# Reordering of the SP queue's x/side input loads in the opening periods of the batch pipeline

A Trainium2 kernel in raw Bass, reviewed for correctness before it was run.

## The reference

~~~python
import numpy as np
import jax
import jax.numpy as jnp
def _softmax(x, axis=-1):
    return jax.nn.softmax(x, axis=axis)
def _gelu(x):
    return jax.nn.gelu(x, approximate=True)
def _silu(x):
    return jax.nn.silu(x)
def _sigmoid(x):
    return jax.nn.sigmoid(x)
def _layernorm(x, axis=-1, eps=1e-05):
    m = jnp.mean(x, axis=axis, keepdims=True)
    v = jnp.var(x, axis=axis, keepdims=True)
    return (x - m) / jnp.sqrt(v + eps)
def _scatter_add(tgt, idx, src, axis=0):
    return tgt.at[idx].add(src)
def _segment_sum(src, seg, n):
    return jax.ops.segment_sum(src, seg, n)
kernel_name = 'mk_cond_resid_d2_seqx_r4_6cd693'
def setup_inputs(seed: int=0):
    np.random.seed(seed)
    _w = jnp.asarray
    def _rec_inputs():
        import jax
        import jax.numpy as jnp
        _rk = jax.random.key(seed)
        x = 7.22e-05 + 1 * jax.random.normal(jax.random.fold_in(_rk, 1), (8, 256, 256), jnp.float32)
        _lenS = 256 - jax.random.randint(jax.random.fold_in(_rk, 7), (8,), 0, max(1, 256 // 4) + 1, jnp.int32)
        _lenS2 = 256 - jax.random.randint(jax.random.fold_in(_rk, 8), (8,), 0, max(1, 256 // 4) + 1, jnp.int32)
        fside_BxSxS_0 = 4.13588e-05 + 0.999923 * jax.random.normal(jax.random.fold_in(_rk, 11), (8, 256, 256), jnp.float32)
        itok_B_18_1004 = jax.random.randint(jax.random.fold_in(_rk, 12), (8,), 18, 1005, jnp.int32)
        itok_B_0_2 = jax.random.randint(jax.random.fold_in(_rk, 13), (8,), 0, 3, jnp.int32)
        return (x, fside_BxSxS_0, itok_B_18_1004, itok_B_0_2)
    x, fside_BxSxS_0, itok_B_18_1004, itok_B_0_2 = _rec_inputs()
    def _L0_cond_setup():
        import jax, jax.numpy as jnp
        import numpy as np
        B, L1, L2, DIN, DOUT, H = (8, 256, 256, 256, 256, 16)
        DH = DOUT // H
        SCALE = 1.0 / np.sqrt(DH).astype(np.float32)
        key = jax.random.key(seed)
        ks = jax.random.split(key, 13)
        s = 0.02
        return {'seq1': jax.random.normal(ks[0], (B, L1, DIN), jnp.float32), 'seq2': jax.random.normal(ks[1], (B, L2, DIN), jnp.float32), 'seq_len1': jax.random.randint(ks[2], (B,), 1, L1 + 1, jnp.int32), 'Wq': jax.random.normal(ks[3], (DIN, DOUT), jnp.float32) * s, 'bq': jnp.zeros((DOUT,), jnp.float32), 'Wk': jax.random.normal(ks[4], (DIN, DOUT), jnp.float32) * s, 'bk': jnp.zeros((DOUT,), jnp.float32), 'Wv': jax.random.normal(ks[5], (DIN, DOUT), jnp.float32) * s, 'bv': jnp.zeros((DOUT,), jnp.float32), 'Wo': jax.random.normal(ks[6], (DOUT, DOUT), jnp.float32) * s, 'bo': jnp.zeros((DOUT,), jnp.float32), 'b_prev': jax.random.normal(ks[7], (1, 1, DIN), jnp.float32) * s, 'b_self': jax.random.normal(ks[8], (1, 1, DIN), jnp.float32) * s}
    _L0_cond_all = _L0_cond_setup()
    _L0_cond_in = {k: v for k, v in _L0_cond_all.items() if k in ('Wq', 'bq', 'Wk', 'bk', 'Wv', 'bv', 'Wo', 'bo', 'b_prev', 'b_self')}
    del _L0_cond_all
    def _L1_cond_setup():
        import jax, jax.numpy as jnp
        import numpy as np
        NEG_INF = -1e+30
        key = jax.random.key(seed)
        k1, k2, k3, k4, k5 = jax.random.split(key, 5)
        B, S, D, A = (16, 256, 256, 64)
        hidden = jax.random.normal(k1, (B, S, D), dtype=jnp.float32)
        W1 = jax.random.normal(k2, (D, A), dtype=jnp.float32) / np.sqrt(D)
        b1 = jax.random.normal(k3, (A,), dtype=jnp.float32) * 0.01
        v = jax.random.normal(k4, (A,), dtype=jnp.float32) / np.sqrt(A)
        prompt_type_ids = jax.random.randint(k5, (B,), 0, 3, dtype=jnp.int32)
        return {'hidden': hidden, 'W1': W1, 'b1': b1, 'v': v, 'prompt_type_ids': prompt_type_ids}
    _L1_cond_all = _L1_cond_setup()
    _L1_cond_in = {k: v for k, v in _L1_cond_all.items() if k in ('W1', 'b1', 'v')}
    del _L1_cond_all
    return {'x': x, 'fside_BxSxS_0': fside_BxSxS_0, 'itok_B_18_1004': itok_B_18_1004, 'itok_B_0_2': itok_B_0_2, 'L0_cond_Wq': _L0_cond_in['Wq'], 'L0_cond_bq': _L0_cond_in['bq'], 'L0_cond_Wk': _L0_cond_in['Wk'], 'L0_cond_bk': _L0_cond_in['bk'], 'L0_cond_Wv': _L0_cond_in['Wv'], 'L0_cond_bv': _L0_cond_in['bv'], 'L0_cond_Wo': _L0_cond_in['Wo'], 'L0_cond_bo': _L0_cond_in['bo'], 'L0_cond_b_prev': _L0_cond_in['b_prev'], 'L0_cond_b_self': _L0_cond_in['b_self'], 'L1_cond_W1': _L1_cond_in['W1'], 'L1_cond_b1': _L1_cond_in['b1'], 'L1_cond_v': _L1_cond_in['v']}
def reference(x, fside_BxSxS_0, itok_B_18_1004, itok_B_0_2, L0_cond_Wq, L0_cond_bq, L0_cond_Wk, L0_cond_bk, L0_cond_Wv, L0_cond_bv, L0_cond_Wo, L0_cond_bo, L0_cond_b_prev, L0_cond_b_self, L1_cond_W1, L1_cond_b1, L1_cond_v):
    import jax
    import jax.numpy as jnp
    def _L0_cond_ref(seq1, seq2, seq_len1, Wq, bq, Wk, bk, Wv, bv, Wo, bo, b_prev, b_self):
        import jax, jax.numpy as jnp
        import numpy as np
        B, L1, L2, DIN, DOUT, H = (8, 256, 256, 256, 256, 16)
        DH = DOUT // H
        SCALE = 1.0 / np.sqrt(DH).astype(np.float32)
        b, l1, _ = seq1.shape
        l2 = seq2.shape[1]
        query = seq2 + b_self
        key = jnp.concatenate([seq1 + b_prev, seq2 + b_self], 1)
        value = jnp.concatenate([seq1, seq2], 1)
        q = (query @ Wq + bq).reshape(b, l2, H, DH).transpose(0, 2, 1, 3)
        k = (key @ Wk + bk).reshape(b, l1 + l2, H, DH).transpose(0, 2, 1, 3)
        v = (value @ Wv + bv).reshape(b, l1 + l2, H, DH).transpose(0, 2, 1, 3)
        score_prev = jnp.einsum('bhqd,bhkd->bhqk', q, k[:, :, :l1]) * SCALE
        score_self = (q * k[:, :, l1:]).sum(-1, keepdims=True) * SCALE
        mask = jnp.arange(l1)[None, :] < seq_len1[:, None]
        score_prev = jnp.where(mask[:, None, None, :], score_prev, -jnp.inf)
        score = jnp.concatenate([score_prev, score_self], -1)
        weights = jax.nn.softmax(score, axis=-1)
        attn = jnp.einsum('bhqk,bhkd->bhqd', weights[..., :-1], v[:, :, :l1])
        attn = attn + weights[..., -1:] * v[:, :, l1:]
        attn = attn.transpose(0, 2, 1, 3).reshape(b, l2, H * DH)
        return attn @ Wo + bo
    def _L1_cond_ref(hidden, W1, b1, v, prompt_type_ids):
        import jax, jax.numpy as jnp
        import numpy as np
        NEG_INF = -1e+30
        B, S, D = hidden.shape
        attn_in = jnp.tanh(jnp.einsum('bsd,da->bsa', hidden, W1) + b1)
        scores = jnp.einsum('bsa,a->bs', attn_in, v)
        idx = jnp.arange(S)
        j = idx[:, None]
        l = idx[None, :]
        prefix_m = l <= j
        postfix_m = l >= j
        cloze_m = l != j
        pt = prompt_type_ids[:, None, None]
        mask = jnp.where(pt == 0, prefix_m[None], jnp.where(pt == 1, postfix_m[None], cloze_m[None]))
        masked_scores = jnp.where(mask, scores[:, None, :], NEG_INF)
        p = jax.nn.softmax(masked_scores, axis=-1)
        cnt = jnp.sum(mask, axis=-1).astype(hidden.dtype)
        pooled = jnp.einsum('bjl,bld->bjd', p, hidden) / cnt[..., None]
        return pooled
    x = x + _L0_cond_ref(x, fside_BxSxS_0, itok_B_18_1004, L0_cond_Wq, L0_cond_bq, L0_cond_Wk, L0_cond_bk, L0_cond_Wv, L0_cond_bv, L0_cond_Wo, L0_cond_bo, L0_cond_b_prev, L0_cond_b_self)
    x = x + _L1_cond_ref(x, L1_cond_W1, L1_cond_b1, L1_cond_v, itok_B_0_2)
    return x
_drawn_inputs = setup_inputs
def setup_inputs(seed=0):
    import zlib
    import numpy as np
    out = dict(_drawn_inputs(seed))
    spreads = {'L0_cond_bq': (0.0, 0.8),
     'L0_cond_bk': (0.0, 2.0),
     'L0_cond_bv': (0.0, 0.975),
     'L0_cond_bo': (0.0, 0.1)}
    factors = {'fside_BxSxS_0': 8.0,
     'L0_cond_Wq': 8.0,
     'L0_cond_Wk': 8.0,
     'L0_cond_Wv': 6.575,
     'L0_cond_b_prev': 8.0,
     'L0_cond_b_self': 8.0,
     'L1_cond_W1': 4.599,
     'L1_cond_b1': 64.0,
     'L1_cond_v': 5.02}
    for name, (base, spread) in spreads.items():
        noise = np.random.default_rng([zlib.crc32(name.encode()), seed]).standard_normal(out[name].shape)
        drawn = base * np.exp(spread * noise) if base else spread * noise
        out[name] = jnp.asarray(drawn.astype(out[name].dtype))
    for name, factor in factors.items():
        out[name] = (out[name] * factor).astype(out[name].dtype)
    return out
~~~

## The kernel before

This version passed the check below.

Parts that the change does not touch are left out, as marked.

~~~python
from contextlib import ExitStack
import concourse.bass as bass
from concourse import mybir
F32 = mybir.dt.float32
F32R = mybir.dt.float32r
I32 = mybir.dt.int32
ALU = mybir.AluOpType
ACT = mybir.ActivationFunctionType
AX = mybir.AxisListType
P = 128
MASKED = -1e30
SHARED = [
    ("TS", 1, 1, ("st_lo", 1)), ("PV0", -1, 2, ("pv_copied", 1)),
    ("MT1", -1, 0, ("mt_copied", 2)), ("AT", -2, 3, ("at_lo", 1)), ("TX", 1, 2, ("xt_lo", 1)),
    ("Q", 1, 0, ("q_copied", 1)),
    ("WO", -2, 1, ("x1_done", 1)),
    ("PV1", -1, 3, ("pv_copied", 2)),
    ("X1T", -2, 0, ("x1t_copied", 1)), ("K", 1, 2, ("k_copied", 1)),
    ("KS", 1, 1, ("prod_done", 1)),
    ("Z", -2, 0, ("tanh_done", 1)),
    ("PV2", -1, 3, ("pv_copied", 3)),
    ("MT0", 0, 0, ("mt_copied", 1)), ("SB", -2, 2, ("masked_done", 1)), ("VS", 1, 1, ("vs_copied", 1)),
# ... lines 23 to 28 left out
BANKS = 4
PER_BATCH = {"mt_copied": 2, "num_done": 2, "pv_copied": 4}
def build(nc, x, side, seq_len, kind, Wq, bq, Wk, bk, Wv, bv, Wo, bo, b_prev, b_self, W1, b1, v, out):
    B, S, D = x.shape
    DH = 16
    H = D // DH
    NJ = H // 2
    KB = D // P
    A = W1.shape[1]
    ROWS = 3 * DH
    R_MASK, R_MAX = ROWS, ROWS + 1
    KM = ROWS + 1
    KF = ROWS + 3
    SLOTS = H
    LAG = 12
    GRP = 4
    NG = H // GRP
    MG = 8
    NM = H // MG
    MJ = MG // 2
    QSCALE = 1.0 / DH ** 0.5
    assert (S, D, H, KB, SLOTS) == (256, 256, 16, 2, 16)
    with ExitStack() as ctx:
        def sb(name, shape, dt=F32):
            return ctx.enter_context(nc.sbuf_tensor(name, shape, dt))
        def ps(name, shape):
            return ctx.enter_context(nc.psum_tensor(name, shape, F32))
        sems = {}
        def sem(name):
            sems[name] = ctx.enter_context(nc.semaphore(name))
            return sems[name]
        ps_max = ps("ps_max", [P, 2, KB, S])
        ps_exp = ps("ps_exp", [P, 2, KB, S])
        ps_any = ps("ps_any", [P, BANKS, KB, S])
        ident = sb("ident", [P, P])
        zeros = sb("zeros", [P, P])
        w_raw = sb("w_raw", [P, 4, KB, D])
        w_hi = sb("w_hi", [P, 4, KB, D], F32R)
        w_lo = sb("w_lo", [P, 4, KB, D], F32R)
        w1 = sb("w1", [P, KB, A])
        b1_col = sb("b1_col", [A, 1])
        v_col = sb("v_col", [A, 1])
        v_wide = sb("v_wide", [A, P])
        bqk_raw = sb("bqk_raw", [P, 2, 2])
        bqk_part = sb("bqk_part", [P, 3, 2])
        bqk_col = sb("bqk_col", [P, 3, 2])
        bin_col = sb("bin_col", [P, KB, 2])
        bv_wide = sb("bv_wide", [P, D])
        bo_wide = sb("bo_wide", [P, D])
        bin_parts = sb("bin_parts", [P, KB, 2, 2], F32R)
        headsum = sb("headsum", [P, NJ], F32R)
        len_i = sb("len_i", [B, 1], I32)
        len_f = sb("len_f", [B, 1])
        key_pos = sb("key_pos", [B, S])
        mask_row = sb("mask_row", [B, S], F32)
        kind_i = sb("kind_i", [P, B], I32)
        kind_f = sb("kind_f", [P, B])
        is0 = sb("is0", [P, B])
        is1 = sb("is1", [P, B])
        code = sb("code", [P, B])
        rowpos = sb("rowpos", [P, KB])
        side_of = sb("side_of", [P, KB, S])
        cnt = sb("cnt", [P, B, KB])
        cnt_a = sb("cnt_a", [P, KB])
        cnt_b = sb("cnt_b", [P, KB])
        x_sb = sb("x_sb", [P, 2, KB, D])
        s_sb = sb("s_sb", [P, 2, KB, D])
        xt_hi = sb("xt_hi", [P, KB, S], F32R)
        xt_lo = sb("xt_lo", [P, KB, S], F32R)
        st_hi = sb("st_hi", [P, KB, S], F32R)
        st_lo = sb("st_lo", [P, KB, S], F32R)
        q_full = sb("q_full", [P, 2, S])
        k_full = sb("k_full", [P, 2, S])
        q_hi = sb("q_hi", [P, 2, S], F32R)
        q_lo = sb("q_lo", [P, 2, S], F32R)
        k_hi = sb("k_hi", [P, 2, S], F32R)
        k_lo = sb("k_lo", [P, 2, S], F32R)
        prod = sb("prod", [P, 2, S])
        prod_hi = sb("prod_hi", [P, 2, S], F32R)
        prod_lo = sb("prod_lo", [P, 2, S], F32R)
        q_rows = [sb(f"q_rows{i}", [P, NJ, S], F32R) for i in range(2)]
        k_rows = [sb(f"k_rows{i}", [P, NJ, S], F32R) for i in range(2)]
        v_aug = [sb(f"v_aug{i}", [P, KB, H, 32]) for i in range(2)]
        v_self = sb("v_self", [P, 2, KB, D])
        s_self = sb("s_self", [P, 2, NM, KB, 2, MJ])
        s_max = sb("s_max", [P, NM, KB, 2, MJ])
        t_max = sb("t_max", [P, NM, KB, 2, MJ])
        neg_max = sb("neg_max", [P, NM, KB, 2, 2, MJ])
        mt_sb = sb("mt_sb", [4 * MJ, NM, S])
        p_arg = sb("p_arg", [P, KB, H])
        p_self = sb("p_self", [P, KB, H])
        pt = sb("pt", [P, 2 * GRP, KB, S])
        o_sb = sb("o_sb", [P, NG, S])
        vs_p = sb("vs_p", [P, KB, D])
        den = sb("den", [P, KB, H])
        rden = sb("rden", [P, KB, H])
        num = sb("num", [P, KB, D])
        attn = sb("attn", [P, KB, D])
        at_hi = sb("at_hi", [P, KB, S], F32R)
        at_lo = sb("at_lo", [P, KB, S], F32R)
        xr_sb = sb("xr_sb", [P, KB, D])
        x_bo = sb("x_bo", [P, KB, D])
        x1 = sb("x1", [P, KB, D])
        x1t = sb("x1t", [P, KB, S])
        z_sb = sb("z_sb", [A, S])
        hidden = sb("hidden", [P, KB, S])
        masked = sb("masked", [P, KB, S])
        row_max = sb("row_max", [P, KB])
        pool_p = sb("pool_p", [P, KB, S])
        pool_pt = sb("pool_pt", [P, KB, S])
        pool_sum = sb("pool_sum", [P, KB])
        pool_den = sb("pool_den", [P, KB])
        pool_r = sb("pool_r", [P, KB])
        o_out = sb("o_out", [P, KB, D])
        q_spill = nc.dram_tensor("q_spill", [2, 3, P, S], F32).ap()
        k_spill = nc.dram_tensor("k_spill", [2, 3, P, S], F32).ap()
        mask_dram = nc.dram_tensor("mask_dram", [B, S], F32).ap()
        consts_loaded = sem("consts_loaded")
        bias_loaded = sem("bias_loaded")
        lens_loaded = sem("lens_loaded")
        weights_loaded = [sem(f"weights_loaded{n}") for n in range(4)]
        pool_zero = sem("pool_zero")
        ident_ready = sem("ident_ready")
        pool_const = sem("pool_const")
        masks_ready = sem("masks_ready")
        masks_stored = sem("masks_stored")
        dve_const = sem("dve_const")
        len_ready, code_ready, v_wide_ready = sem("len_ready"), sem("code_ready"), sem("v_wide_ready")
        w_hi_ready = sem("w_hi_ready")
        w_lo_ready = sem("w_lo_ready")
        bias_ready = sem("bias_ready")
        bias_copied = sem("bias_copied")
        rows_one = sem("rows_one")
        v_zeroed = sem("v_zeroed")
        bias_scaled = sem("bias_scaled")
        bin_hi_done, bin_lo_done, bias_part_done = sem("bin_hi_done"), sem("bin_lo_done"), sem("bias_part_done")
        headsum_ready = sem("headsum_ready")
        x_loaded = [sem(f"x_loaded{i}") for i in range(2)]
        s_loaded = [sem(f"s_loaded{i}") for i in range(2)]
        xr_loaded = sem("xr_loaded")
        xt_ready, xt_hi_done, xt_lo_done = sem("xt_ready"), sem("xt_hi_done"), sem("xt_lo")
        st_ready, st_hi_done, st_lo_done = sem("st_ready"), sem("st_hi_done"), sem("st_lo")
        q_ready, q_full_done, q_copied, q_lo_done = sem("q_ready"), sem("q_full_done"), sem("q_copied"), sem("q_lo_done")
        k_ready, k_full_done, k_copied, k_lo_done = sem("k_ready"), sem("k_full_done"), sem("k_copied"), sem("k_lo_done")
        q_spilled, k_spilled = sem("q_spilled"), sem("k_spilled")
        q_placed, k_placed = ([sem(f"{name}_placed{g}") for g in range(NM)] for name in "qk")
        prod_hi_done, prod_lo_done = sem("prod_hi_done"), sem("prod_lo_done")
        ks_ready, prod_done, ss_ready, ss_copied = sem("ks_ready"), sem("prod_done"), sem("ss_ready"), sem("ss_copied")
        v_ready, v_copied, vs_ready, vs_copied = sem("v_ready"), sem("v_copied"), sem("vs_ready"), sem("vs_copied")
        max_scored, max_found = sem("max_scored"), sem("max_found")
        total_max, neg_hi, neg_done = sem("total_max"), sem("neg_hi"), sem("neg_done")
        mt_ready, mt_copied = sem("mt_ready"), sem("mt_copied")
        max_placed = [sem(f"max_placed{g}") for g in range(NM)]
        p_arg_done, p_self_done = sem("p_arg_done"), sem("p_self_done")
        scored, p_ready, pv_ready, pv_copied = sem("scored"), sem("p_ready"), sem("pv_ready"), sem("pv_copied")
        vs_p_done, nat_ready = sem("vs_p_done"), sem("nat_ready")
        den_done, rden_done, num_done, attn_done = sem("den_done"), sem("rden_done"), sem("num_done"), sem("attn_done")
        at_ready, at_hi_done, at_lo_done = sem("at_ready"), sem("at_hi_done"), sem("at_lo")
        wo_ready, x_bo_done, x1_done = sem("wo_ready"), sem("x_bo_done"), sem("x1_done")
        x1t_ready, x1t_copied, z_ready, tanh_done = sem("x1t_ready"), sem("x1t_copied"), sem("z_ready"), sem("tanh_done")
        sb_ready, hidden_done, masked_done, row_max_done = sem("sb_ready"), sem("hidden_done"), sem("masked_done"), sem("row_max_done")
        pool_p_done, pt_ready, pt_copied = sem("pool_p_done"), sem("pt_ready"), sem("pt_copied")
        po_ready, pool_den_done, pool_r_done, out_done, out_stored = (
            sem("po_ready"), sem("pool_den_done"), sem("pool_r_done"), sem("out_done"), sem("out_stored"))
        def live(i, k):
            return not isinstance(i, int) or 0 <= 2 * i + k < B
        def count(i, k, per, done):
            n = i * (2 * per) + (k * per + done)
            return n if not isinstance(i, int) or n > 0 else None
        def row(dram, i, k):
            names = " ".join("abc"[:len(dram.shape) - 1])
            return dram.rearrange(f"(i k) {names} -> i k {names}", k=2)[i + k // 2, k % 2]
        def bank_free(step, i, k):
            at, bank = next((n, entry[2]) for n, entry in enumerate(SHARED) if entry[0] == step)
            for back in range(at - 1, -2 * len(SHARED), -1):
                name, offset, used, (reader, done) = SHARED[back % len(SHARED)]
                kk = k + back // len(SHARED) + offset
                if used == bank and live(i, kk):
                    return bank, sems[reader], count(i, kk, PER_BATCH.get(reader, 1), done)
            return bank, None, None
        PERIODS = [(n // 2, n % 2) for n in range(-1, B + 2)]
        LOOP_FROM, LOOP_TO = 1, 3
        BEFORE, BODY, AFTER = PERIODS[:4], (1, 2), PERIODS[8:]
        x_rows = x.rearrange("b (t p) d -> b p t d", p=P)
        s_rows = side.rearrange("b (t p) d -> b p t d", p=P)
        out_rows = out.rearrange("b (t p) d -> b p t d", p=P)
        block = ctx.enter_context(nc.Block())
        @block.sync
        def _(sp):
            def load(i, k):
                if live(i, k):
                    par = k % 2
                    if (n := count(i, k, 1, -1)) is not None:
                        sp.wait_ge(xt_ready, n)
                    sp.dma_start(x_sb[:, par], row(x_rows, i, k)).then_inc(x_loaded[par], 16)
                    if (n := count(i, k, 1, -1)) is not None:
                        sp.wait_ge(st_ready, n)
                    sp.dma_start(s_sb[:, par], row(s_rows, i, k)).then_inc(s_loaded[par], 16)
            def store(i, k):
                if live(i, k):
                    sp.wait_ge(out_done, count(i, k, 1, 1))
                    sp.dma_start(row(out_rows, i, k), o_out[:]).then_inc(out_stored, 16)
            def spill(i, k, hi, lo, lo_done, pattern, dram, placed, placed_per, spilled):
                n_lo = held(count(i, k, 1, 1))
                if (n := held(count(i, k, placed_per, 0))) is not None:
                    for half in placed:
                        sp.wait_ge(half, n)
                sp.wait_ge(lo_done, n_lo)
                for c, part in enumerate(pattern):
                    src = (hi, lo)[part][:].bitcast(F32)
                    sp.dma_start(dram[:, c].rearrange("e p t -> p e t"), src).then_inc(spilled, 16)
            def held(n):
                return n if n is None or isinstance(n, int) else sp.to_reg(n)
            def place(dram, rows, placed, g):
                for e in range(2):
                    sp.dma_start(rows[64 * e:64 * e + ROWS, MJ * g:MJ * g + MJ].bitcast(F32),
                                 dram[e].rearrange("c (d j) t -> (c d) j t", d=DH)[:, MJ * g:MJ * g + MJ]
                                 ).then_inc(placed[g], 16)
            def place_max(i, k, g):
                par = k % 2
                sp.wait_ge(mt_copied, count(i, k, NM, g + 1))
                for e in range(2):
                    sp.dma_start(q_rows[par][64 * e + R_MAX:64 * e + R_MAX + 2, MJ * g:MJ * g + MJ, :].bitcast(F32),
                                 mt_sb[2 * MJ * e:2 * MJ * e + 2 * MJ, g, :]).then_inc(max_placed[g], 16)
            def period(i, k):
                b, nxt, prv = (i, k), (i, k + 1), (i, k - 1)
                if not isinstance(i, int) or 2 * i + k >= 1:
                    load(*nxt)
                if live(*prv):
                    place_max(*prv, 1)
                store(i, k - 3)
                if live(*nxt):
                    spill(*nxt, q_hi, q_lo, q_lo_done, (0, 0, 1), q_spill, q_placed, 32, q_spilled)
                    spill(*nxt, k_hi, k_lo, k_lo_done, (0, 1, 0), k_spill, k_placed, 48, k_spilled)
                if live(*b):
                    place_max(*b, 0)
                if live(*nxt):
                    par = (k + 1) % 2
                    mask = row(mask_dram, *nxt).unsqueeze(0).unsqueeze(0).broadcast_to([2, MJ, S])
                    n_spilled = held(count(*nxt, 48, 48))
                    n_scored = [held(count(*nxt, H, MG * (g + 1) - 2 * H)) for g in range(NM)]
                    for g in range(NM):
                        if n_scored[g] is not None:
                            sp.wait_ge(scored, n_scored[g])
                        elif g == 0:
                            sp.wait_ge(rows_one, par + 1)
                        if g == 0:
                            sp.wait_ge(q_spilled, n_spilled)
                        place(q_spill, q_rows[par], q_placed, g)
                        if g == 0:
                            sp.wait_ge(k_spilled, n_spilled)
                            if isinstance(i, int):
                                sp.wait_ge(masks_stored, 16)
                        place(k_spill, k_rows[par], k_placed, g)
                        sp.dma_start(k_rows[par][R_MASK:R_MASK + 65:64, MJ * g:MJ * g + MJ].bitcast(F32), mask
                                     ).then_inc(k_placed[g], 16)
                if live(*prv):
                    if (n := count(*prv, 1, 0)) is not None:
                        sp.wait_ge(x_bo_done, n)
                    sp.dma_start(xr_sb[:], row(x_rows, *prv)).then_inc(xr_loaded, 16)
            def load_weight(n):
                sp.dma_start(w_raw[:, n], (Wq, Wk, Wv, Wo)[n].rearrange("(k p) n -> p k n", p=P)
                             ).then_inc(weights_loaded[n], 16)
            sp.dma_start(s_sb[:, 0], s_rows[0]).then_inc(s_loaded[0], 16)
            load_weight(0)
            sp.dma_start(x_sb[:, 0], x_rows[0]).then_inc(x_loaded[0], 16)
            load_weight(1)
            with nc.allow_non_contiguous_dma("bias vectors, once"):
                for n, vec in enumerate((b_self, b_prev)):
                    sp.dma_start(bin_col[:, :, n], vec.rearrange("a b (k p) -> p (a b k)", p=P)
                                 ).then_inc(bias_loaded, 16)
                for n, vec in enumerate((bq, bk)):
                    sp.dma_start(bqk_raw[:, n, :], vec.rearrange("(j e d) -> d j e", e=2, d=DH)
                                 ).then_inc(bias_loaded, 16)
            sp.dma_start(len_i[:], seq_len.unsqueeze(1)).then_inc(lens_loaded, 16)
            load_weight(2)
            sp.dma_start(bv_wide[:], bv.partition_broadcast(P)).then_inc(consts_loaded, 16)
            sp.dma_start(kind_i[:], kind.partition_broadcast(P)).then_inc(consts_loaded, 16)
            sp.dma_start(bo_wide[:], bo.partition_broadcast(P)).then_inc(consts_loaded, 16)
            sp.dma_start(w1[:], W1.rearrange("(k p) a -> p k a", p=P)).then_inc(consts_loaded, 16)
            sp.dma_start(b1_col[:], b1.unsqueeze(1)).then_inc(consts_loaded, 16)
            sp.dma_start(v_col[:], v.unsqueeze(1)).then_inc(consts_loaded, 16)
            load_weight(3)
            load(0, 1)
            sp.wait_ge(masks_ready, 1)
            sp.dma_start(mask_dram, mask_row[:]).then_inc(masks_stored, 16)
            for i, k in BEFORE:
                period(i, k)
            with sp.Fori(LOOP_FROM, LOOP_TO) as i:
                for k in BODY:
                    period(i, k)
            for i, k in AFTER:
                period(i, k)
            store(B // 2 - 1, 1)
            sp.wait_ge(out_stored, 16 * B)
        @block.gpsimd
        def _(pool):
            def ones_rows(par):
                nc.gpsimd.memset(q_rows[par][:].bitcast(F32), 1.0)
                nc.gpsimd.memset(k_rows[par][:].bitcast(F32), 1.0).then_inc(rows_one, 1)
            nc.gpsimd.memset(ident[:], 0.0).then_inc(pool_zero, 1)
            nc.gpsimd.memset(side_of[:], 0.0).then_inc(pool_zero, 1)
            pool.wait_ge(pool_zero, 1)
            nc.gpsimd.affine_select(out=ident[:], in_=ident[:], compare_op=ALU.not_equal, fill=1.0, base=0,
                                    pattern=[[-1, P]], channel_multiplier=1).then_inc(ident_ready, 1)
            nc.gpsimd.iota(key_pos[:], pattern=[[1, S]], base=0, channel_multiplier=0,
                           allow_small_or_imprecise_dtypes=True).then_inc(pool_const, 1)
            ones_rows(0)
            nc.gpsimd.iota(rowpos[:], pattern=[[P, KB]], base=0, channel_multiplier=1,
                           allow_small_or_imprecise_dtypes=True).then_inc(pool_const, 1)
            pool.wait_ge(pool_zero, 2)
            nc.gpsimd.affine_select(out=side_of[:], in_=side_of[:], compare_op=ALU.is_ge, fill=1.0, base=0,
                                    pattern=[[P, KB], [-1, S]], channel_multiplier=1).then_inc(pool_const, 1)
            pool.wait_ge(pool_const, 3)
            nc.gpsimd.affine_select(out=side_of[:], in_=side_of[:], compare_op=ALU.is_ge, fill=-1.0, base=0,
                                    pattern=[[-P, KB], [1, S]], channel_multiplier=-1).then_inc(pool_const, 1)
            def split_lo(i, k, full_done, hi_done, full, hi, lo, lo_done, spilled):
                pool.wait_ge(full_done, count(i, k, 1, 1))
                pool.wait_ge(hi_done, count(i, k, 1, 1))
                if (n := count(i, k, 48, 0)) is not None:
                    pool.wait_ge(spilled, n)
                nc.gpsimd.tensor_tensor(lo[:], full[:], hi[:].bitcast(F32), ALU.subtract).then_inc(lo_done, 1)
            def period(i, k):
                b, nxt, prv = (i, k), (i, k + 1), (i, k - 1)
                if live(*prv):
                    par = (k - 1) % 2
                    pool.wait_ge(p_self_done, count(*prv, 1, 1))
                    pool.wait_ge(vs_copied, count(*prv, 1, 1))
                    if (n := count(*prv, 2, 0)) is not None:
                        pool.wait_ge(num_done, n)
                    for t in range(KB):
                        last = nc.gpsimd.tensor_tensor(
                            vs_p[:, t].rearrange("p (h d) -> p h d", d=DH),
                            v_self[:, par, t].rearrange("p (h d) -> p h d", d=DH),
                            p_self[:, t].unsqueeze(2).broadcast_to([P, H, DH]), ALU.mult)
                    last.then_inc(vs_p_done, 1)
                if live(*nxt):
                    split_lo(*nxt, q_full_done, q_copied, q_full, q_hi, q_lo, q_lo_done, q_spilled)
                    split_lo(*nxt, k_full_done, k_copied, k_full, k_hi, k_lo, k_lo_done, k_spilled)
                    pool.wait_ge(prod_hi_done, count(*nxt, 1, 1))
                    if (n := count(*nxt, 1, 0)) is not None:
                        pool.wait_ge(ss_ready, n)
                    nc.gpsimd.tensor_tensor(prod_lo[:], prod[:], prod_hi[:].bitcast(F32), ALU.subtract
                                            ).then_inc(prod_lo_done, 1)
                if isinstance(i, int) and i < 0:
                    ones_rows(1)
                if live(*prv):
                    if (n := count(*prv, 1, 0)) is not None:
                        pool.wait_ge(at_ready, n)
                    for t in range(KB):
                        pool.wait_ge(num_done, count(*prv, 2, t + 1))
                        nc.gpsimd.tensor_tensor(
                            attn[:, t].rearrange("p (h d) -> p h d", d=DH),
                            num[:, t].rearrange("p (h d) -> p h d", d=DH),
                            rden[:, t].unsqueeze(2).broadcast_to([P, H, DH]), ALU.mult).then_inc(attn_done, 1)
                    pool.wait_ge(xr_loaded, count(*prv, 16, 16))
                    if (n := count(*prv, 1, 0)) is not None:
                        pool.wait_ge(x1_done, n)
                    nc.gpsimd.tensor_tensor(x_bo[:], xr_sb[:], bo_wide[:].unsqueeze(1).broadcast_to([P, KB, D]),
                                            ALU.add).then_inc(x_bo_done, 1)
            for i, k in BEFORE:
                period(i, k)
            with pool.Fori(LOOP_FROM, LOOP_TO) as i:
                for k in BODY:
                    period(i, k)
            for i, k in AFTER:
                period(i, k)
        @block.scalar
        def _(act):
            def max_rows_copy(i, k, g, pi, pk):
                act.wait_ge(mt_ready, count(i, k, NM, g + 1))
                if (n := count(i, k, 32, 0)) is not None:
                    act.wait_ge(max_placed[g], n)
                nc.scalar.activation(mt_sb[:, g, :], ps_any[0:4 * MJ, bank_free(f"MT{g}", pi, pk)[0], 0, :],
                                     ACT.Copy).then_inc(mt_copied, 1)
            def exps(i, k, h):
                act.wait_ge(scored, count(i, k, H, h + 1))
                if (n := count(i, k, NG, h // GRP - 1)) is not None:
                    act.wait_ge(pv_ready, n)
                nc.scalar.activation(pt[:, h % 8], ps_exp[:, h % 2], ACT.Exp).then_inc(p_ready, 1)
            def pv_copy(i, k, g):
                act.wait_ge(pv_ready, count(i, k, NG, g + 1))
                if (n := count(i, k, 2, 0)) is not None:
                    act.wait_ge(nat_ready, n)
                nc.scalar.activation(o_sb[:, g], ps_any[:, bank_free(f"PV{g}", i, k)[0], 0, :], ACT.Copy).then_inc(pv_copied, 1)
            def weight_hi(n):
                act.wait_ge(weights_loaded[n], 16)
                for kb in range(KB):
                    dst, src = w_hi[:, n, kb], w_raw[:, n, kb]
                    if n < 2:
                        dst = dst.rearrange("p (e d j) -> p e d j", e=2, d=DH)
                        src = src.rearrange("p (j e d) -> p e d j", e=2, d=DH)
                    nc.scalar.activation(dst, src, ACT.Copy, scale=QSCALE if n == 0 else 1.0
                                         ).then_inc(w_hi_ready, 1)
            def period(i, k):
                b, nxt, prv, old = (i, k), (i, k + 1), (i, k - 1), (i, k - 2)
                first = isinstance(i, int) and i < 0
                for s in range(SLOTS):
                    if s == 1 and live(*nxt):
                        act.wait_ge(st_ready, count(*nxt, 1, 1))
                        if (n := count(*nxt, 1, 0)) is not None:
                            act.wait_ge(vs_ready, n)
                        nc.scalar.activation(st_hi[:], ps_any[:, bank_free("TS", i, k)[0]], ACT.Copy
                                             ).then_inc(st_hi_done, 1)
                        if first:
                            weight_hi(1)
                    g = {1: 0, 5: 1, 9: 2, 13: 3}.get(s)
                    if g is not None and live(*prv):
                        pv_copy(*prv, g)
                    if s == 1 and live(*prv):
                        max_rows_copy(*prv, 1, i, k)
                    if s == 9 and live(*b):
                        max_rows_copy(*b, 0, i, k)
                    if s == 2:
                        if live(*old):
                            act.wait_ge(at_ready, count(*old, 1, 1))
                            if (n := count(*old, 1, 0)) is not None:
                                act.wait_ge(wo_ready, n)
                            nc.scalar.activation(at_hi[:], ps_any[:, bank_free("AT", i, k)[0]], ACT.Copy
                                                 ).then_inc(at_hi_done, 1)
                        if live(*nxt):
                            act.wait_ge(xt_ready, count(*nxt, 1, 1))
                            if (n := count(*nxt, 1, 0)) is not None:
                                act.wait_ge(v_ready, n)
                            nc.scalar.activation(xt_hi[:], ps_any[:, bank_free("TX", i, k)[0]], ACT.Copy
                                                 ).then_inc(xt_hi_done, 1)
                        if first:
                            weight_hi(2)
                    if s == 3 and live(*nxt):
                        qk_copy(*nxt, "Q", i, k)
                    if s == 4 and live(*prv):
                        act.wait_ge(p_arg_done, count(*prv, 1, 1))
                        if (n := count(*prv, 1, 0)) is not None:
                            act.wait_ge(vs_p_done, n)
                            act.wait_ge(den_done, count(*prv, 2, 0))
                        nc.scalar.activation(p_self[:], p_arg[:], ACT.Exp).then_inc(p_self_done, 1)
                    if s == 6 and live(*old):
                        act.wait_ge(x1t_ready, count(*old, 1, 1))
                        if (n := count(*old, 1, 0)) is not None:
                            act.wait_ge(z_ready, n)
                        nc.scalar.activation(x1t[:], ps_any[:, bank_free("X1T", i, k)[0]], ACT.Copy
                                             ).then_inc(x1t_copied, 1)
                    if s == 7 and live(*nxt):
                        qk_copy(*nxt, "K", i, k)
                        if first:
                            weight_hi(3)
                    if s == 8 and live(*old):
                        act.wait_ge(z_ready, count(*old, 1, 1))
                        if (n := count(*old, 1, 0)) is not None:
                            act.wait_ge(sb_ready, n)
                        nc.scalar.activation(z_sb[:], ps_any[0:A, bank_free("Z", i, k)[0], 0, :], ACT.Tanh,
                                             bias=b1_col[:, 0:1]).then_inc(tanh_done, 1)
                    if s == 11 and live(*nxt):
                        par = (k + 1) % 2
                        act.wait_ge(ss_ready, count(*nxt, 1, 1))
                        if (n := count(*nxt, 1, -1)) is not None:
                            act.wait_ge(p_arg_done, n)
                        nc.scalar.activation(s_self[:, par].rearrange("p g t e j -> p (g t e j)"),
                                             ps_any[:, bank_free("SS", i, k)[0], 0, 0:2 * H], ACT.Copy
                                             ).then_inc(ss_copied, 1)
                    if s == 11 and live(*old):
                        act.wait_ge(row_max_done, count(*old, 1, 1))
                        if (n := count(*old, 1, 0)) is not None:
                            act.wait_ge(pt_ready, n)
                            act.wait_ge(pool_den_done, n)
                        for t in range(KB):
                            nc.scalar.activation(pool_p[:, t], masked[:, t], ACT.Exp,
                                                 bias=row_max[:, t:t + 1], accum_out=pool_sum[:, t:t + 1]
                                                 ).then_inc(pool_p_done, 1)
                    if s == 13 and live(*old):
                        act.wait_ge(pt_ready, count(*old, 1, 1))
                        if (n := count(*old, 1, 0)) is not None:
                            act.wait_ge(po_ready, n)
                        nc.scalar.activation(pool_pt[:], ps_any[:, bank_free("PT", i, k)[0]], ACT.Copy
                                             ).then_inc(pt_copied, 1)
                    who = b if s >= LAG else prv
                    if live(*who):
                        exps(*who, (s - LAG) % SLOTS)
            def qk_copy(i, k, step, pi, pk):
# ... lines 508 to 537 left out
        def _(dve):
# ... lines 539 to 627 left out
            def period(i, k):
                b, nxt, prv, old = (i, k), (i, k + 1), (i, k - 1), (i, k - 2)
                first = isinstance(i, int) and i < 0
                for s in range(SLOTS):
                    if s == 1:
# ... lines 633 to 778 left out
        def _(pe):
# ... lines 780 to 861 left out
            def period(i, k):
                b, nxt, prv, old = (i, k), (i, k + 1), (i, k - 1), (i, k - 2)
                first = isinstance(i, int) and i < 0
                banks = {}
                for s in range(SLOTS):
# ... lines 867 to 881 left out
                    if live(*old):
# ... lines 883 to 886 left out
                        if s == 3:
                            bank = take_bank("WO", i, k)
                            pe.wait_ge(at_hi_done, count(*old, 1, 1))
                            pe.wait_ge(at_lo_done, count(*old, 1, 1))
                            if isinstance(i, int):
                                pe.wait_ge(w_lo_ready, 4)
                            products(bank, at_hi, at_lo, 3, False).then_inc(wo_ready, 1)
# ... lines 894 to 897 left out
                        if s == 7:
                            bank = take_bank("Z", i, k)
                            pe.wait_ge(x1t_copied, count(*old, 1, 1))
                            if isinstance(i, int):
                                pe.wait_ge(consts_loaded, 6 * 16)
                            for kb in range(KB):
# ... lines 904 to 906 left out
                        if s == 9:
                            bank = take_bank("SB", i, k)
                            pe.wait_ge(tanh_done, count(*old, 1, 1))
                            if isinstance(i, int):
                                pe.wait_ge(v_wide_ready, 1)
                            pe.matmul(bank[:, 0], v_wide[:], z_sb[:], start=True, stop=True).then_inc(sb_ready, 1)
# ... lines 913 to 986 left out
_INS = ["x", "fside_BxSxS_0", "itok_B_18_1004", "itok_B_0_2", "L0_cond_Wq", "L0_cond_bq", "L0_cond_Wk",
        "L0_cond_bk", "L0_cond_Wv", "L0_cond_bv", "L0_cond_Wo", "L0_cond_bo", "L0_cond_b_prev",
        "L0_cond_b_self", "L1_cond_W1", "L1_cond_b1", "L1_cond_v"]
def kernel(**inputs):
# ... lines 991 to 995 left out
    for name in _INS:
        a = _np.ascontiguousarray(inputs[name])
        arrays[f"in_{name}"] = a
        args.append(nc.dram_tensor(f"in_{name}", a.shape, mybir.dt.from_np(a.dtype), kind="ExternalInput").ap())
    out = nc.dram_tensor("out_0", inputs["x"].shape, F32, kind="ExternalOutput").ap()
# ... lines 1001 to 1003 left out
~~~

## The change

The SP queue should prefetch inputs earlier in the opening periods without placing batch 1's load in the startup sequence. `load(0, 1)` leaves the preamble. The first periods instead load two batches ahead, after the Q/K spills and before `place_max`. Later periods, including the hardware loop, keep loading `nxt` at their start. The reuse waits on `xt_ready` and `st_ready` stay inside `load`.

~~~diff
--- before.py
+++ after.py
@@ -251,16 +251,19 @@
                     sp.dma_start(q_rows[par][64 * e + R_MAX:64 * e + R_MAX + 2, MJ * g:MJ * g + MJ, :].bitcast(F32),
                                  mt_sb[2 * MJ * e:2 * MJ * e + 2 * MJ, g, :]).then_inc(max_placed[g], 16)
             def period(i, k):
                 b, nxt, prv = (i, k), (i, k + 1), (i, k - 1)
-                if not isinstance(i, int) or 2 * i + k >= 1:
+                ahead = isinstance(i, int) and 2 * i + k < 2
+                if not ahead:
                     load(*nxt)
                 if live(*prv):
                     place_max(*prv, 1)
                 store(i, k - 3)
                 if live(*nxt):
                     spill(*nxt, q_hi, q_lo, q_lo_done, (0, 0, 1), q_spill, q_placed, 32, q_spilled)
                     spill(*nxt, k_hi, k_lo, k_lo_done, (0, 1, 0), k_spill, k_placed, 48, k_spilled)
+                if ahead:
+                    load(i, k + 2)
                 if live(*b):
                     place_max(*b, 0)
                 if live(*nxt):
                     par = (k + 1) % 2
@@ -308,9 +311,8 @@
             sp.dma_start(w1[:], W1.rearrange("(k p) a -> p k a", p=P)).then_inc(consts_loaded, 16)
             sp.dma_start(b1_col[:], b1.unsqueeze(1)).then_inc(consts_loaded, 16)
             sp.dma_start(v_col[:], v.unsqueeze(1)).then_inc(consts_loaded, 16)
             load_weight(3)
-            load(0, 1)
             sp.wait_ge(masks_ready, 1)
             sp.dma_start(mask_dram, mask_row[:]).then_inc(masks_stored, 16)
             for i, k in BEFORE:
                 period(i, k)
~~~

## The check

The check is the build for the chip, then a run in the instruction-level simulator with its race detector on. The run must end, and the outputs must be finite and agree with the reference within bounds. The ways it can end:

A. it passes
B. a data race: two accesses to the same memory (SBUF, PSUM or DRAM) that nothing orders, a PSUM bank conflict among them
C. a semaphore race: a wait that different increments can meet, or an increment or clear that is not ordered with a wait and can change what the wait sees
D. deadlock or hang: instructions wait on each other for ever, whether the build finds the cycle, the simulator stops, or the run times out
E. NaN or inf turns up in an output or on the way
F. wrong values: finite, but they differ from the reference by more than the check allows
G. a read of memory that was never written or still holds another tile's data, or an access out of bounds
H. the build refuses the kernel: no space, an operand or instruction that the hardware rules do not allow, or a check of the builder such as low-precision accumulation
I. the chip stops the program with an error

## The review, before the run

Only SP's order of loads changes. The objects touched are `x_sb`, `s_sb`, `x_loaded[par]`, `s_loaded[par]` and SP's program order.

**Which batch each period loads.** `PERIODS` starts at n = -1, with n = 2i + k and B = 8. `BEFORE` covers n = -1, 0, 1, 2. The loop covers n = 3..6 and `AFTER` covers n = 7..9.

Old code:
- The preamble loads batches 0 and 1.
- Period n >= 1 loads n+1, so each of batches 2..7 is loaded once.

New code, `ahead = isinstance(i, int) and 2 * i + k < 2`:
- n = -1: `load(-1, 3)`, batch 1, parity 1.
- n = 0: `load(0, 2)`, batch 2, parity 0.
- n = 1: `load(0, 3)`, batch 3, parity 1.
- n = 2: not ahead, so `load(*nxt)` = `load(1, 1)`, which is batch 3 again.
- n = 3..6: batches 4..7.

The step from "two ahead" to "one ahead" therefore issues batch 3 twice. No line skips the second one.

**Ordering of the duplicate.**
- The first load of batch 3 waits for `xt_ready` >= 0+3-1 = 2. The second waits for 2+1-1 = 2, which already holds.
- Neither wait says that the first copy has landed or that PE has finished reading batch 3.
- Between the two, SP waits on `mt_copied` for batch 1, `scored` for batch 0, and the spills of batch 2. None of these depends on batch 3's load.
- Both DMAs write `x_sb[:, 1]` and `s_sb[:, 1]` with nothing ordering them. The Trainium skill's DMA page says two DMAs on one queue are not ordered; only the completion semaphore orders them.
- PE transposes batch 3 in period n = 2. After batches 1 and 3, its parity-1 wait should need 32, which the first copy already supplies. The second copy can be writing the buffer while PE reads it. The bytes are identical, but the accesses are unordered and the race detector is on.

**Semaphore counts.** `x_loaded[1]` should reach 16, 32, 48, 64 after batches 1, 3, 5, 7. It now reaches 16, 32, 48 (duplicate), 64, 80.
- PE's wait for batch 3 can be met partly by the duplicate's increments.
- Batch 5's wait for 48 is met before batch 5 is loaded, so PE could transpose stale batch 3 data. The same slip hits batch 7.
- `s_loaded[1]` has the same fault.
- Parity 0 is clean: batches 0, 2, 4, 6 load once each.

**What fails first.** The second batch 3 DMA, in period n = 2, comes before any stale batch 5 read, so a race report should precede wrong values. The detector could name the ambiguous semaphore wait instead. The write over an unacknowledged write, or over PE's read, looks earlier.

**Checked and safe.**
- Indices: `row` uses `i + k // 2, k % 2`, so (-1, 3) gives [0, 1] and (0, 3) gives [1, 1]. Parity `k % 2` is right for k = 3.
- `count(-1, 3, 1, -1)` is 0 and returns None. Batch 1 is the first use of its slot, so it needs no wait.
- Batch 2 at n = 0 waits for `xt_ready` and `st_ready` >= 1, which protects slot 0.
- Deadlock: batch 1 now follows the spills of batch 0. Those need only batch 0's Q/K, and batch 1 is first needed in period n = 0. At n = 1 the spill of batch 2 already implies `xt_ready` >= 3, so `load(0, 3)` does not block.
- Spills, `place`, `place_max`, mask store, stores and `xr_sb` keep their waits and counts.
- Shapes, dtypes, PSUM banks and numerics are unchanged, and no new operand form appears for the build to refuse.

**Least trust:** the handover from `load(i, k + 2)` at n = 1 to `load(*nxt)` at n = 2.

Chances: A 3%, B 64%, C 22%, D 2%, E 1%, F 6%, G 1%, H 0.5%, I 0.5%.

Forecast: B

## The result

The version failed with a data race.

~~~text
RaceCondition: Single-core race (core 0)
WRITE(x_sb) without proper synchronization with prior op WRITE(x_sb) that updates x_loaded1 to 32, but this WRITE only waited on x_loaded1 >= 16. Both are SDMA packets (numbered per (queue, engine) ring, over the whole run, in the order their producers registered them): prior is packets on HWDGE queue of SP (qSPDynamicHW) engines 0,1,2,3,4,5,6,7,8,9,10,11,12,13,14,15 (#64 on engine 0); current is packets on HWDGE queue of SP (qSPDynamicHW) engines 0,1,2,3,4,5,6,7,8,9,10,11,12,13,14,15 (#79 on engine 0): same ring (engine 0), but no packet from #64 up to (not including) #79 carries DMB or WB, a [cut]
Prior Instruction I-144 :  SP DMACopy wait:S[xt_ready]>=2 out=[dt.float32@x_sb_set+512:[[1024, 128], [256, 2], [1, 256]]] in=[dt.float32@in_x_set+196608:[[256, 128], [32768, 2], [1, 256]]] queue=qSPDynamicHW mode=Copy oob_is_err=True cce_op=AluOpType.bypass single_packet=False ant_dge_precooked=True  update:S[x_loaded1]+=16
Current Instruction I-167 :  SP DMACopy wait:S[xt_ready]>=2 out=[dt.float32@x_sb_set+512:[[1024, 128], [256, 2], [1, 256]]] in=[dt.float32@in_x_set+196608:[[256, 128], [32768, 2], [1, 256]]] queue=qSPDynamicHW mode=Copy oob_is_err=True cce_op=AluOpType.bypass single_packet=False ant_dge_precooked=True  update:S[x_loaded1]+=16
~~~

## The repair

A later version passed the same check. Against the failing version:

~~~diff
--- before.py
+++ after.py
@@ -246,28 +246,27 @@
                                  ).then_inc(placed[g], 16)
             def place_max(i, k, g):
                 par = k % 2
                 sp.wait_ge(mt_copied, count(i, k, NM, g + 1))
                 for e in range(2):
                     sp.dma_start(q_rows[par][64 * e + R_MAX:64 * e + R_MAX + 2, MJ * g:MJ * g + MJ, :].bitcast(F32),
                                  mt_sb[2 * MJ * e:2 * MJ * e + 2 * MJ, g, :]).then_inc(max_placed[g], 16)
             def period(i, k):
                 b, nxt, prv = (i, k), (i, k + 1), (i, k - 1)
-                ahead = isinstance(i, int) and 2 * i + k < 2
-                if not ahead:
+                if not isinstance(i, int) or 2 * i + k > 2:
                     load(*nxt)
                 if live(*prv):
                     place_max(*prv, 1)
                 store(i, k - 3)
                 if live(*nxt):
                     spill(*nxt, q_hi, q_lo, q_lo_done, (0, 0, 1), q_spill, q_placed, 32, q_spilled)
                     spill(*nxt, k_hi, k_lo, k_lo_done, (0, 1, 0), k_spill, k_placed, 48, k_spilled)
-                if ahead:
+                if isinstance(i, int) and 2 * i + k < 2:
                     load(i, k + 2)
                 if live(*b):
                     place_max(*b, 0)
                 if live(*nxt):
                     par = (k + 1) % 2
                     mask = row(mask_dram, *nxt).unsqueeze(0).unsqueeze(0).broadcast_to([2, MJ, S])
                     n_spilled = held(count(*nxt, 48, 48))
                     n_scored = [held(count(*nxt, H, MG * (g + 1) - 2 * H)) for g in range(NM)]
                     for g in range(NM):
~~~

## Which parts matter

Each of these was run through the same check:

- only the part of the repair at lines 264 to 264 (from `if ahead:`) of the failing version: failed with a data race, as before

## Why

**The fault.** Batch 3 is loaded twice into the same half of `x_sb`, because two prefetch distances meet without a gap.

`PERIODS` starts at n = -1, with n = 2i + k. `BEFORE` holds n = -1, 0, 1, 2, and the loop covers n = 3 to 6. The failing version sets `ahead = isinstance(i, int) and 2 * i + k < 2`. Where it holds, `load(i, k + 2)` fetches batch n + 2. Otherwise `load(*nxt)` fetches batch n + 1.

- n = -1: `load(-1, 3)`, batch 1.
- n = 0: `load(0, 2)`, batch 2.
- n = 1: `load(0, 3)`, batch 3, buffer half 1.
- n = 2: `ahead` is false, so `load(1, 1)`, batch 3 and half 1 again.
- n = 3 to 6: batches 4 to 7.

Going back from two ahead to one ahead needs one period that loads nothing. Here n = 2 should have been that period.

**How the message follows.** Both instructions read `in_x_set+196608`. A batch holds 256 × 256 = 65536 elements, so this is batch 3. Both write `x_sb_set+512`, the start of half 1.

The reuse wait uses `count(i, k, 1, -1)`. For (0, 3) it gives 0 + 3 - 1 = 2, and for (1, 1) it gives 2 + 1 - 1 = 2. The tool prints `S[xt_ready]>=2` on both. This wait protects the half against the readers of batch 1. It says nothing about another copy of batch 3.

Batch 1 takes `x_loaded1` to 16 and the first copy of batch 3 takes it to 32. The second copy is known to follow only 16, as the message says. In the code between the two writes of `x_sb`, SP waits on `st_ready` for batch 1, on `mt_copied` for batch 1, on spills of batch 2, on `masks_stored` and on `scored` for batch 0. None of them covers the first copy's completion. Being on the same ring does not help, since the tool finds no barrier packet between #64 and #79.

The same duplicate exists on `s_sb[:, 1]` and `s_loaded[1]`, because `load` issues both transfers.

**The repair.** The line that matters is `if not isinstance(i, int) or 2 * i + k > 2:`. At n = 2 it is false, so `load(1, 1)` is not issued. The loop still loads batches 4 to 7, because there `i` is not an int. Batches 1 to 7 are now each loaded once by `load`, and `x_loaded[1]` reaches 16, 32, 48, 64 again.

This is a cure and not a silencing. The extra transfer and its extra increments are gone, and no wait was added to cover them.

The change of `if ahead:` to `if isinstance(i, int) and 2 * i + k < 2:` writes out the same condition. Run alone, it failed with a data race as before. It is needed in the repair only because the name `ahead` is removed. The first part without it was not run.

**Not settled.** The run stopped at the write-write report on `x_sb`. Whether the detector would next have named `s_sb`, a read by PE or the surplus semaphore count is not shown. PE's waits on `x_loaded` and `s_loaded` are not among the lines shown.

## On a chip

Harm is possible, though no chip run is shown. The second copy writes the same bytes, but its surplus 16 on `x_loaded[1]` and `s_loaded[1]` could let a later odd batch, from batch 5 on, be read before its load has landed; that rests on the counts in the code and on consumer waits that are left out. The Trainium skill's page "DMA: Bandwidth & Descriptors" states that DMAs through one engine are not ordered and that only the full completion count shows the data has landed.

## The review in hindsight

The review was right. The deciding step was writing out the batch that each period loads, up to "n = 2: not ahead, so `load(*nxt)` = `load(1, 1)`, which is batch 3 again."

It then computed both reuse waits. "The first load of batch 3 waits for `xt_ready` >= 0+3-1 = 2. The second waits for 2+1-1 = 2" is exactly what the tool printed on the two instructions.

It also checked what SP waits on between the two loads and found nothing that covers the first copy. Placing the second write in n = 2, before any wrong handover for batch 5, correctly put the race ahead of wrong values. It left open whether the report would name the earlier write, the read by PE or the semaphore wait; the tool named the write.

## What to carry to other kernels

When a change alters how far ahead a pipeline loads in some periods only, list the batch that each period loads, across the prologue, the loop and the tail. Where each period is meant to load one new batch into the buffer, every batch must appear once: stepping from two ahead back to one ahead needs one period that loads nothing. A reuse wait on the buffer's previous reader does not order two loads of the same batch, and neither does sharing a DMA queue. Compare the semaphore's total increments with the number of loads intended, since a duplicate also shifts every later count.
